# A change to a kernel

A Trainium2 kernel in raw Bass. Each change is traced through the code before it is run; then its result is given, and at the end why.

## The inputs

From the reference program:

~~~python
kernel_name = 'mk_adj_ffn_d1_adj_r2_494dba'
_drawn_inputs = setup_inputs
def setup_inputs(seed: int=0):
    np.random.seed(seed)
    _w = jnp.asarray
    def _rec_inputs():
        import jax
        import jax.numpy as jnp
        _gk = jax.random.key(seed)
        x = -0.0002928 + 1 * jax.random.normal(jax.random.fold_in(_gk, 1), (32, 256, 256), jnp.float32)
        _a = jax.random.bernoulli(jax.random.fold_in(_gk, 2), 0.0625, (32, 256, 256))
        adj = _a.astype(jnp.int32)
        return (x, adj)
    x, adj = _rec_inputs()
    def _L0_gnn_setup():
        import jax, jax.numpy as jnp
        import numpy as np
        NEG_SLOPE = 0.2
        key = jax.random.key(seed)
        k1, k2, k3, k4, k5 = jax.random.split(key, 5)
        B, N, H = (8, 512, 256)
        node_features = jax.random.normal(k1, (B, N, H), dtype=jnp.float32)
        adjacency_matrix = jax.random.randint(k2, (B, N, N), 0, 2, dtype=jnp.int32)
        scale = 1.0 / np.sqrt(2 * H)
        attn_w_src = jax.random.uniform(k3, (H,), jnp.float32, -scale, scale)
        attn_w_dst = jax.random.uniform(k4, (H,), jnp.float32, -scale, scale)
        attn_b = jax.random.uniform(k5, (1,), jnp.float32, -scale, scale)
        return {'node_features': node_features, 'adjacency_matrix': adjacency_matrix, 'attn_w_src': attn_w_src, 'attn_w_dst': attn_w_dst, 'attn_b': attn_b}
    _L0_gnn_all = _L0_gnn_setup()
    _L0_gnn_in = {k: v for k, v in _L0_gnn_all.items() if k in ('attn_w_src', 'attn_w_dst', 'attn_b')}
    del _L0_gnn_all
    def _L0_ffn_setup():
        import jax, jax.numpy as jnp
        import numpy as np
        H = 256
        FF = 4 * H
        E = 8
        K = 2
        B, S = (4, 2048)
        key = jax.random.key(seed)
        ks = jax.random.split(key, 4)
        s = 0.02
        return {'x': jax.random.normal(ks[0], (B, S, H), dtype=jnp.float32), 'Wg': jax.random.normal(ks[1], (H, E), dtype=jnp.float32) * s, 'bg': jnp.zeros((E,), dtype=jnp.float32), 'W1': jax.random.normal(ks[2], (E, H, FF), dtype=jnp.float32) * s, 'b1': jnp.zeros((E, FF), dtype=jnp.float32), 'W2': jax.random.normal(ks[3], (E, FF, H), dtype=jnp.float32) * s, 'b2': jnp.zeros((E, H), dtype=jnp.float32)}
    _L0_ffn_all = _L0_ffn_setup()
    _L0_ffn_in = {k: v for k, v in _L0_ffn_all.items() if k in ('Wg', 'bg', 'W1', 'b1', 'W2', 'b2')}
    del _L0_ffn_all
    return {'x': x, 'adj': adj, 'L0_gnn_attn_w_src': _L0_gnn_in['attn_w_src'], 'L0_gnn_attn_w_dst': _L0_gnn_in['attn_w_dst'], 'L0_gnn_attn_b': _L0_gnn_in['attn_b'], 'L0_ffn_Wg': _L0_ffn_in['Wg'], 'L0_ffn_bg': _L0_ffn_in['bg'], 'L0_ffn_W1': _L0_ffn_in['W1'], 'L0_ffn_b1': _L0_ffn_in['b1'], 'L0_ffn_W2': _L0_ffn_in['W2'], 'L0_ffn_b2': _L0_ffn_in['b2']}
def setup_inputs(seed=0):
    import zlib
    import numpy as np
    out = dict(_drawn_inputs(seed))
    spreads = {'L0_ffn_bg': (0.0, 0.1), 'L0_ffn_b1': (0.0, 0.35), 'L0_ffn_b2': (0.0, 0.1)}
    factors = {}
    for name, (base, spread) in spreads.items():
        noise = np.random.default_rng([zlib.crc32(name.encode()), seed]).standard_normal(out[name].shape)
        drawn = base * np.exp(spread * noise) if base else spread * noise
        out[name] = jnp.asarray(drawn.astype(out[name].dtype))
    for name, factor in factors.items():
        out[name] = (out[name] * factor).astype(out[name].dtype)
    return out
~~~

## The kernel

This version passes the check below. Parts that the changes do not touch are left out, as marked.

~~~python
from contextlib import ExitStack
import concourse.bass as bass
from concourse import mybir
F32 = mybir.dt.float32
F16 = mybir.dt.float16
BF16 = mybir.dt.bfloat16
I32 = mybir.dt.int32
ALU = mybir.AluOpType
ACT = mybir.ActivationFunctionType
AX = mybir.AxisListType
P = 128
GRAPHS = 32
N = 256
H = 256
E = 8
FF = 1024
RB = N // P
KT = H // P
FT = FF // P
TOKENS = GRAPHS * N
TRASH = P
TILE = 256
SUB = TILE // P
TILES = (2 * TOKENS) // TILE + E - 1
REGION = TOKENS + TILE
NULL_BASE = E * REGION
WORDS = H + 4
EPS = 1e-5
SLOPE = 0.2
BIG = 1e30
WSCALE = 256.0
MAGIC = 1597463007.0
U = 8
BATCH = 4
COLS = BATCH * RB
HALF = KT * FF
LN_STEPS = 13
STAGES = 40
class At:
    def __init__(self, unit, m, o):
        self.unit, self.m, self.o = unit, m, o
        self.i = unit * m + o
    def back(self, n):
        return At(self.unit, self.m, self.o - n)
    def slot(self, n):
        return self.o % n
    def turn(self, n):
        return (self.unit // n) * self.m + self.o // n
    def within(self, n):
        return not isinstance(self.i, int) or 0 <= self.i < n
def until(eng, sem, value):
    if not isinstance(value, int) or value > 0:
        eng.wait_ge(sem, value)
def capped(value, n):
    return min(value, n) if isinstance(value, int) else value
def build_gat_moe(nc, x, adj, w_src, w_dst, attn_b, w_gate, b_gate, w1, b1, w2, b2, out):
    rows = nc.dram_tensor("expert_rows", [NULL_BASE + TILE, WORDS], F32, kind="Internal").ap()
# ... lines 58 to 63 left out
    with ctx:
        def sb(name, shape, dt):
            return ctx.enter_context(nc.sbuf_tensor(name, shape, dt))[tuple(slice(0, n) for n in shape)]
        def sem(name):
            return ctx.enter_context(nc.semaphore(name))
        ctx.enter_context(nc.allow_non_contiguous_dma(reason="a few small vectors"))
        ctx.enter_context(nc.allow_low_precision(reason="places are whole numbers below 2^24"))
        W = sb("W", [P, E * 4 * HALF], F16)
        arena_at = [4 * 4 * HALF]
        def arena(words, dt=F32):
            a = arena_at[0]
            arena_at[0] += 2 * words
            assert arena_at[0] <= E * 4 * HALF
            v = W[:, a:a + 2 * words]
            return v if dt == F16 else v.bitcast(dt)
# ... lines 79 to 91 left out
        row_region = sb("row_region", [P, 2 * COLS * WORDS], F32)
# ... lines 93 to 111 left out
        before = sb("before", [P, P], BF16)
# ... lines 113 to 169 left out
        bank = [ctx.enter_context(nc.psum_tensor(f"bank{i}", [P, 512], F32)) for i in range(4)]
        o_ps = ctx.enter_context(nc.psum_tensor("o_ps", [P, RB, 512], F32))
        bank += [None, None] + [ctx.enter_context(nc.psum_tensor(f"bank{i}", [P, 512], F32)) for i in (6, 7)]
# ... lines 173 to 178 left out
        ad_ps = small[:, 0:RB * 2].rearrange("p (r a) -> p r a", r=RB)
        lg_ps = small[:, 16:16 + RB * E].rearrange("p (r e) -> p r e", r=RB)
        pre_ps = small[:, 64:64 + COLS * E].rearrange("p (c e) -> p c e", c=COLS)
        tot_ps = small[:, 128:128 + E]
        b1T_ps = small[:, 256:256 + E * FT]
        xT_ps = bank[0][:, :].rearrange("p (k n) -> p k n", k=KT)
        h_ps = [bank[1], bank[2], bank[3], bank[6]]
        h_ps = [b[:, :].rearrange("p (f n) -> p f n", f=2) for b in h_ps]
        y_ps = [o_ps[:, i, :].rearrange("p (s h) -> p s h", s=SUB) for i in range(2)]
        x_in = [sem(f"x_in{i}") for i in range(8)]
        adj_in = [sem(f"adj_in{i}") for i in range(4)]
        x2_stored = [sem(f"x2_stored{i}") for i in range(4)]
        scatter_done = [sem(f"scatter_done{i}") for i in range(8)]
        vectors_in = sem("vectors_in")
        const_steps = sem("const_steps")
        vconst_done = sem("vconst_done")
        trash_zeroed = sem("trash_zeroed")
        b1_turned = sem("b1_turned")
        b1_ready = sem("b1_ready")
        stats1_steps = sem("stats1_steps")
        stats2_steps = sem("stats2_steps")
        root_steps = sem("root_steps")
        nf_ready = sem("nf_ready")
        nfT_ready = sem("nfT_ready")
        nfT_copied = sem("nfT_copied")
        ad_ready = sem("ad_ready")
        ad_copied = sem("ad_copied")
        diag_ready = sem("diag_ready")
        mask_ready = sem("mask_ready")
        scores_ready = sem("scores_ready")
        rowmax_steps = sem("rowmax_steps")
        exp_ready = sem("exp_ready")
        e1T_ready = sem("e1T_ready")
        e2T_ready = sem("e2T_ready")
        e1T_copied = sem("e1T_copied")
        probsT_ready = sem("probsT_ready")
        attn_ready = sem("attn_ready")
        x2_steps = sem("x2_steps")
        xn_ready = sem("xn_ready")
        xnT_ready = sem("xnT_ready")
        xnT_copied = sem("xnT_copied")
        logits_ready = sem("logits_ready")
        logits_copied = sem("logits_copied")
        choose_steps = sem("choose_steps")
        prefix_ready = sem("prefix_ready")
        gate_exp = sem("gate_exp")
        place_steps = sem("place_steps")
        plan_steps = sem("plan_steps")
        padded = sem("padded")
        w_in = [sem(f"w_in{i}") for i in range(2)]
        w_hi = sem("w_hi")
        w_lo = sem("w_lo")
        xr_in = [sem(f"xr_in{i}") for i in range(2)]
        xT_ready = sem("xT_ready")
        xT_hi = sem("xT_hi")
        xT_lo = sem("xT_lo")
        hidden_ready = sem("hidden_ready")
        silu_ready = sem("silu_ready")
        parts_steps = sem("parts_steps")
        y_ready = sem("y_ready")
        ysum_ready = sem("ysum_ready")
        weight_steps = sem("weight_steps")
        yout_ready = sem("yout_ready")
        tok_copied = sem("tok_copied")
        added = sem("added")
        passed = {k: sem(f"passed_{k}") for k in ("pe", "act", "dve", "pool", "sp")}
        def settle(eng, who):
            eng.sem_inc(passed[who], 1)
        CONSTS = 21
        CHOOSE = 14
        PLACE = 13
        PLAN = 19
        def ticks(eng, tick):
            for k in range(U):
                tick(At(U, 0, k))
            with eng.Fori(1, GRAPHS // U) as m:
                for k in range(U):
                    tick(At(U, m, k))
            for k in range(GRAPHS, STAGES):
                tick(At(U, k // U, k % U))
        SPLIT_STEPS = 2 * ((E - 2 + 1) // 2) + 1
        TURNS = (TILES - SPLIT_STEPS) // 2 - 1
        assert SPLIT_STEPS + 2 * TURNS + 2 == TILES
        def steps(eng, step):
            for t in range(SPLIT_STEPS):
                step(At(2, 0, t))
            with eng.Fori(0, TURNS) as m:
                for o in range(2):
                    step(At(2, m, SPLIT_STEPS + o))
            for t in range(TILES - 2, TILES + 2):
                step(At(2, 0, t))
        def w_at(e, part):
            return (e * 4 + part) * HALF
        block = ctx.enter_context(nc.Block())
        @block.sync
        def _(sp):
            def load_x(g):
                if g.within(GRAPHS):
                    until(sp, x2_steps, 3 * (g.i - 7))
                    settle(sp, "sp")
                    sp.dma_start(xb[g.slot(8)], x_rows[bass.ds(g.i, 1)].rearrange("g p r h -> (g p) r h"))\
                        .then_inc(x_in[g.slot(8)], 16)
            def load_adj(g):
                if g.within(GRAPHS):
                    until(sp, mask_ready, g.i - 3)
                    settle(sp, "sp")
                    sp.dma_start(adjb[g.slot(4)], adj_rows[bass.ds(g.i, 1)].rearrange("g p r n -> (g p) r n"))\
                        .then_inc(adj_in[g.slot(4)], 16)
            def store_x2(g):
                if g.within(GRAPHS):
                    until(sp, x2_steps, 3 * (g.i + 1))
                    settle(sp, "sp")
                    sp.dma_start(out_rows[bass.ds(g.i, 1)].rearrange("g p r h -> (g p) r h"), x2[g.slot(4)])\
                        .then_inc(x2_stored[g.slot(4)], 16)
            def load_w(q):
                until(sp, w_lo, q - 1)
                src = w1_rows if q % 2 == 0 else w2_rows
                sp.dma_start(stage[q % 2][:, :].rearrange("p (k f) -> p k f", k=KT if q % 2 == 0 else FT),
                             src[q // 2]).then_inc(w_in[q % 2], 16)
            load_x(At(U, 0, 0))
            load_adj(At(U, 0, 0))
            sp.dma_start(w_sd[:, :, 0], w_src.rearrange("(k p) -> p k", p=P)).then_inc(vectors_in, 16)
            sp.dma_start(w_sd[:, :, 1], w_dst.rearrange("(k p) -> p k", p=P)).then_inc(vectors_in, 16)
            sp.dma_start(attn_b_sb[:, :], attn_b.rearrange("(a n) -> a n", a=1).to_broadcast((P, 1)))\
                .then_inc(vectors_in, 16)
            sp.dma_start(wg_sb[:, :, :], w_gate.rearrange("(k p) e -> p k e", p=P)).then_inc(vectors_in, 16)
            for r in range(RB):
                sp.dma_start(bg_sb[:, r, :], b_gate.rearrange("(a n) -> a n", a=1).to_broadcast((P, E)))\
                    .then_inc(vectors_in, 16)
            sp.dma_start(b1_rows[:, :], b1.rearrange("e (t p) -> (e t) p", p=P)).then_inc(vectors_in, 16)
            sp.dma_start(b2_sb[:, :, :].rearrange("p e h -> p (e h)"),
                         b2.rearrange("(a e) h -> a (e h)", a=1).to_broadcast((P, E * H))).then_inc(vectors_in, 16)
            def tick(k):
                store_x2(k.back(8))
                if not (isinstance(k.i, int) and k.i == 0):
                    load_x(k)
                g = k.back(3)
                if not (isinstance(g.i, int) and g.i == 0):
                    load_adj(g)
                if isinstance(k.i, int) and k.i == U - 1:
                    load_w(0)
                    load_w(1)
                    until(sp, vconst_done, 1)
                    sp.dma_start(out[TOKENS:TOKENS + TRASH, :], template[:, 0, 0:H]).then_inc(trash_zeroed, 16)
                if isinstance(k.i, int) and k.i == GRAPHS + 2:
                    until(sp, const_steps, CONSTS)
                    sp.dma_start(rows[NULL_BASE:NULL_BASE + TILE, :].rearrange("(s p) w -> p s w", p=P),
                                 template[:, :, :]).then_inc(padded, 16)
            ticks(sp, tick)
            load_w(2)
            load_w(3)
            until(sp, plan_steps, PLAN)
            for e in range(E):
                end = sp.value_load(region_end[0:1, e:e + 1], min_val=e * REGION, max_val=e * REGION + TOKENS)
                sp.dma_start(rows[bass.ds(end, TILE), :].rearrange("(s p) w -> p s w", p=P),
                             template[:, :, :]).then_inc(padded, 16)
            sp.wait_ge(padded, 16 * (E + 1))
            for s in scatter_done:
                sp.wait_ge(s, 64 * GRAPHS // 8)
            def step(t):
                if t.within(TILES):
                    base = sp.value_load(tile_base[0:1, bass.ds(t.i, 1)], min_val=0, max_val=NULL_BASE)
                    until(sp, xT_ready, t.i - 1)
                    until(sp, weight_steps, 2 * (t.i - 1))
                    until(sp, tok_copied, t.i - 1)
                    settle(sp, "sp")
                    sp.dma_start(xr[t.slot(2)][:, :, :],
                                 rows[bass.ds(base, TILE), :].rearrange("(s p) w -> p s w", p=P))\
                        .then_inc(xr_in[t.slot(2)], 16)
                if isinstance(t.i, int) and t.i < E - 2:
                    load_w(2 * (t.i + 2))
                    load_w(2 * (t.i + 2) + 1)
            steps(sp, step)
        @block.gpsimd
        def _(pool):
            done = [0]
            def const(ins):
                done[0] += 1
                ins.then_inc(const_steps, 1)
                pool.wait_ge(const_steps, done[0])
            const(nc.gpsimd.memset(ident[:, :], 0.0))
            const(nc.gpsimd.affine_select(out=ident[:, :], in_=ident[:, :], compare_op=ALU.not_equal, fill=1.0,
                                          base=0, pattern=[[-1, P]], channel_multiplier=1))
            const(nc.gpsimd.memset(ones[:, :], 1.0))
            const(nc.gpsimd.memset(minus_eye[:, :, :], 0.0))
            const(nc.gpsimd.affine_select(out=minus_eye[:, :, :], in_=minus_eye[:, :, :], compare_op=ALU.not_equal,
                                          fill=-1.0, base=0, pattern=[[P, RB], [-1, N]], channel_multiplier=1))
            for i in range(4):
                const(nc.gpsimd.memset(nf[i][:, :, H:H + 1], 1.0))
            const(nc.gpsimd.memset(ones_bf[:, :], 1.0))
            const(nc.gpsimd.memset(minus_big[:, :], 0.0))
            const(nc.gpsimd.affine_select(out=minus_big[:, :], in_=minus_big[:, :], compare_op=ALU.not_equal,
                                          fill=-BIG, base=0, pattern=[[-1, P]], channel_multiplier=1))
            const(nc.gpsimd.affine_select(out=before[:, :], in_=ones_bf[:, :], compare_op=ALU.is_gt, fill=0.0,
                                          base=0, pattern=[[1, P]], channel_multiplier=-1))
            const(nc.gpsimd.iota(rank[:, :, :], pattern=[[0, COLS], [-1, E]], base=E, channel_multiplier=0,
                                 allow_small_or_imprecise_dtypes=True))
            const(nc.gpsimd.iota(expert_no[:, :], pattern=[[1, E + 1]], base=0, channel_multiplier=0,
                                 allow_small_or_imprecise_dtypes=True))
            const(nc.gpsimd.iota(tile_no[:, :], pattern=[[1, TILES]], base=0, channel_multiplier=0,
                                 allow_small_or_imprecise_dtypes=True))
            const(nc.gpsimd.iota(free_at[:, :], pattern=[[REGION, E]], base=0, channel_multiplier=0,
                                 allow_small_or_imprecise_dtypes=True))
            const(nc.gpsimd.iota(coef[:, :], pattern=[[REGION, E + 1]], base=0, channel_multiplier=0,
                                 allow_small_or_imprecise_dtypes=True))
            const(nc.gpsimd.iota(rowbuf[:, :, H:H + 1].bitcast(I32), pattern=[[P, 2 * COLS], [0, 1]],
                                 base=-2 * BATCH * N, channel_multiplier=1))
            pool.wait_ge(vconst_done, 1)
            const(nc.gpsimd.iota(template[:, 0, H:H + 1].bitcast(I32), pattern=[[0, 1]], base=TOKENS,
                                 channel_multiplier=1))
            const(nc.gpsimd.iota(template[:, 1, H:H + 1].bitcast(I32), pattern=[[0, 1]], base=TOKENS,
                                 channel_multiplier=1))
            assert done[0] == CONSTS, done
            def normalise(g):
                if g.within(GRAPHS):
                    until(pool, root_steps, LN_STEPS * (g.i + 1))
                    until(pool, attn_ready, g.i - 3)
                    settle(pool, "pool")
                    p = g.slot(2)
                    for r in range(RB):
                        nc.gpsimd.tensor_scalar(nf[g.slot(4)][:, r, 0:H], xb[g.slot(8)][:, r, :],
                                                mv[p][:, r, 0:1], rstd[p][:, r:r + 1],
                                                ALU.subtract, ALU.mult).then_inc(nf_ready, 1)
            def spread(g):
                if g.within(GRAPHS):
                    until(pool, ad_copied, g.i + 1)
                    until(pool, scores_ready, g.i - 1)
                    settle(pool, "pool")
                    for j in range(RB):
                        nc.gpsimd.tensor_scalar(diag[g.slot(2)][:, j, :], ident[:, :], ad[g.slot(2)][:, j, 1:2], None,
                                                ALU.mult).then_inc(diag_ready, 1)
            def scatter(g):
                if g.within(GRAPHS):
                    until(pool, xn_ready, 2 * (g.i + 1))
                    until(pool, place_steps, PLACE * (g.turn(BATCH) + 1))
                    settle(pool, "pool")
                    for r in range(RB):
                        c = RB * g.slot(8) + r
                        for places in (slot_1, slot_2):
                            nc.gpsimd.indirect_dma_start(rows, bass.IndirectOffsetOnAxis(ap=places[:, c:c + 1], axis=0),
                                                         rowbuf[:, c, :], None).then_inc(scatter_done[g.slot(8)], 16)
            def tick(k):
                normalise(k)
                spread(k.back(1))
                scatter(k.back(8))
            ticks(pool, tick)
            for i, s in enumerate(x2_stored):
                pool.wait_ge(s, 16 * GRAPHS // 4)
            pool.wait_ge(trash_zeroed, 16)
            def step(t):
                v = t.back(2)
                if v.within(TILES):
                    until(pool, yout_ready, 2 * (v.i + 1))
                    until(pool, tok_copied, v.i + 1)
                    settle(pool, "pool")
                    for s in range(SUB):
                        nc.gpsimd.indirect_dma_start(
                            out, bass.IndirectOffsetOnAxis(ap=place_tok[v.slot(2)][:, s:s + 1], axis=0),
                            yout[v.slot(2)][:, s, :], None, compute_op=ALU.add).then_inc(added, 16)
                        until(pool, added, 16 * (SUB * v.i + s + 1))
                        settle(pool, "pool")
                if t.within(TILES):
                    until(pool, xr_in[t.slot(2)], 16 * (t.turn(2) + 1))
                    settle(pool, "pool")
                    nc.gpsimd.tensor_copy(place_tok[t.slot(2)][:, :], xr[t.slot(2)][:, :, H].bitcast(I32))\
                        .then_inc(tok_copied, 1)
            steps(pool, step)
        @block.scalar
        def _(sc):
            nc_act = nc.scalar.activation
            def exps(g):
                if g.within(GRAPHS):
                    until(sc, rowmax_steps, 5 * (g.i + 1))
                    until(sc, e2T_ready, g.i - 1)
                    for r in range(RB):
                        nc_act(e1[g.slot(2)][:, r, :], s_ps[:, r, :], ACT.Exp,
                               bias=ebias[g.slot(2)][:, 0, r:r + 1]).then_inc(exp_ready, 1)
                        nc_act(e2[g.slot(2)][:, r, :], s_ps[:, r, :], ACT.Exp,
                               bias=ebias[g.slot(2)][:, 1, r:r + 1], scale=SLOPE).then_inc(exp_ready, 1)
            def copy_nfT(g):
                if g.within(GRAPHS):
                    until(sc, nfT_ready, g.i + 1)
                    until(sc, ad_ready, g.i - 1)
                    nc_act(nfT[g.slot(2)], nfT_ps, ACT.Copy).then_inc(nfT_copied, 1)
            def copy_e1T(g):
                if g.within(GRAPHS):
                    until(sc, e1T_ready, g.i + 1)
                    until(sc, probsT_ready, g.i)
                    nc_act(e1T, e1T_ps, ACT.Copy).then_inc(e1T_copied, 1)
            def normalise2(g):
                if g.within(GRAPHS):
                    until(sc, root_steps, LN_STEPS * (g.i + 4))
                    until(sc, scatter_done[g.slot(8)], 64 * g.turn(8))
                    p = (g.o + 3) % 2
                    for r in range(RB):
                        nc_act(rowbuf[:, RB * g.slot(8) + r, 0:H], x2[g.slot(4)][:, r, :], ACT.Identity,
                               bias=shift2[p][:, r:r + 1], scale=rstd[p][:, RB + r:RB + r + 1]).then_inc(xn_ready, 1)
            def copy_xnT(g):
                if g.within(GRAPHS):
                    until(sc, xnT_ready, g.i + 1)
                    until(sc, logits_ready, g.i - 1)
                    nc_act(xnT[g.slot(2)], xnT_ps, ACT.Copy).then_inc(xnT_copied, 1)
            def gate(b):
                until(sc, choose_steps, CHOOSE * (b + 1))
                nc_act(gate_e[:, :], gate_e[:, :], ACT.Exp).then_inc(gate_exp, 1)
            def split_hi(q):
                until(sc, w_in[q % 2], 16 * (q // 2 + 1))
                if q // 2 >= 4:
                    sc.wait_ge(plan_steps, PLAN)
                    for s in x2_stored:
                        sc.wait_ge(s, 16 * GRAPHS // 4)
                a = w_at(q // 2, 2 * (q % 2))
                nc_act(W[:, a:a + HALF], stage[q % 2][:, :], ACT.Copy, scale=WSCALE).then_inc(w_hi, 1)
            def tick(k):
                normalise2(k.back(4))
                copy_nfT(k.back(1))
                exps(k.back(2))
                copy_xnT(k.back(4))
                copy_e1T(k.back(2))
                b = k.back(8)
                if k.o % BATCH == 0 and b.within(GRAPHS):
                    gate(b.turn(BATCH))
            sc.wait_ge(const_steps, 3)
            nc_act(gate_e[:, 0:1], ones[:, 0:1], ACT.Exp).then_inc(passed["act"], 1)
            sc.wait_ge(passed["act"], 1)
            ticks(sc, tick)
            for q in range(4):
                split_hi(q)
            def x_hi(t):
                if t.within(TILES):
                    until(sc, xT_ready, t.i + 1)
                    until(sc, hidden_ready, 4 * (t.i - 1))
                    nc_act(xTh[t.slot(2)][:, :, :], xT_ps, ACT.Copy).then_inc(xT_hi, 1)
            def silu(t):
                if t.within(TILES):
                    e = sc.value_load(tile_expert[0:1, bass.ds(t.i, 1)], min_val=0, max_val=E - 1)
                    for j in range(4):
                        until(sc, hidden_ready, 4 * t.i + j + 1)
                        until(sc, parts_steps, 2 * (4 * t.i + j - 1))
                        settle(sc, "act")
                        for f in range(2):
                            ins = nc_act(act[j % 2][:, f, :], h_ps[j][:, f, :], ACT.Silu,
                                         bias=b1T[:, bass.ds(e * FT + 2 * j + f, 1)], scale=1.0 / WSCALE)
                        ins.then_inc(silu_ready, 1)
            def weigh(t):
                if t.within(TILES):
                    until(sc, ysum_ready, t.i + 1)
                    until(sc, weight_steps, 2 * (t.i + 1))
                    until(sc, added, 32 * (t.i - 1))
                    for s in range(SUB):
                        nc_act(yout[t.slot(2)][:, s, :], ysum[t.slot(2)][:, s, :], ACT.Copy,
                               scale=place_w[t.slot(2)][:, s:s + 1]).then_inc(yout_ready, 1)
            sc.wait_ge(b1_ready, 1)
            sc.wait_ge(plan_steps, PLAN)
            nc_act(gate_e[:, 0:1], ones[:, 0:1], ACT.Silu).then_inc(passed["act"], 1)
            x_hi(At(2, 0, 0))
            def step(t):
                weigh(t.back(2))
                silu(t)
                x_hi(t.back(-1))
                if isinstance(t.i, int) and t.i < E - 2:
                    split_hi(2 * (t.i + 2))
                    split_hi(2 * (t.i + 2) + 1)
            steps(sc, step)
        @block.vector
        def _(dve):
# ... lines 545 to 556 left out
            def stats1(g):
                if g.within(GRAPHS):
                    until(dve, x_in[g.slot(8)], 16 * (g.turn(8) + 1))
                    until(dve, stats1_steps, 4 * g.i)
                    for r in range(RB):
                        v.bn_stats(stat1[:, r, :], xb[g.slot(8)][:, r, :]).then_inc(stats1_steps, 1)
                    until(dve, stats1_steps, 4 * g.i + 2)
                    until(dve, nf_ready, 2 * (g.i - 1))
                    settle(dve, "dve")
                    for r in range(RB):
                        v.bn_aggr(mv[g.slot(2)][:, r, :], stat1[:, r, :]).then_inc(stats1_steps, 1)
            def stats2(g):
                if g.within(GRAPHS):
                    until(dve, x2_steps, 3 * (g.i + 1))
                    until(dve, stats2_steps, 4 * g.i)
                    for r in range(RB):
                        v.bn_stats(stat2[:, r, :], x2[g.slot(4)][:, r, :]).then_inc(stats2_steps, 1)
                    until(dve, stats2_steps, 4 * g.i + 2)
                    settle(dve, "dve")
                    for r in range(RB):
                        v.bn_aggr(mv[(g.o + 3) % 2][:, RB + r, :], stat2[:, r, :]).then_inc(stats2_steps, 1)
# ... lines 578 to 581 left out
                def link(ins):
                    n[0] += 1
                    ins.then_inc(root_steps, 1)
                    until(dve, root_steps, LN_STEPS * k.i + n[0])
# ... lines 586 to 604 left out
            def mask(g):
                if g.within(GRAPHS):
                    until(dve, adj_in[g.slot(4)], 16 * (g.turn(4) + 1))
                    until(dve, scores_ready, g.i - 1)
                    v.tensor_tensor(noedge[g.slot(2)], adjb[g.slot(4)], minus_eye[:, :, :], ALU.is_equal)\
                        .then_inc(mask_ready, 1)
            def copy_ad(g):
                if g.within(GRAPHS):
                    until(dve, ad_ready, g.i + 1)
                    until(dve, rowmax_steps, 5 * (g.i - 1))
                    until(dve, diag_ready, 2 * (g.i - 1))
                    v.tensor_tensor(ad[g.slot(2)][:, :, :], ad_ps, ad_bias[:, :, :], ALU.add).then_inc(ad_copied, 1)
            def row_max(g):
                if not g.within(GRAPHS):
                    return
                n = [0]
                def link(ins):
                    n[0] += 1
                    ins.then_inc(rowmax_steps, 1)
                    until(dve, rowmax_steps, 5 * g.i + n[0])
                a = ad[g.slot(2)][:, :, 0]
                until(dve, ad_copied, g.i + 1)
                until(dve, scores_ready, g.i + 1)
                link(v.tensor_reduce(rmax[:, :], s_ps, AX.X, ALU.max))
                link(v.tensor_tensor(rz[:, :], rmax[:, :], a, ALU.add))
                link(v.scalar_tensor_tensor(out=rm[:, :], in0=rz[:, :], scalar=SLOPE, in1=rz[:, :],
                                            op0=ALU.mult, op1=ALU.max))
                until(dve, exp_ready, 4 * (g.i - 1))
                link(v.tensor_tensor(ebias[g.slot(2)][:, 0, :], a, rm[:, :], ALU.subtract))
                link(v.scalar_tensor_tensor(out=ebias[g.slot(2)][:, 1, :], in0=a, scalar=SLOPE, in1=rm[:, :],
                                            op0=ALU.mult, op1=ALU.subtract))
            def join(g):
                if g.within(GRAPHS):
                    until(dve, e2T_ready, g.i + 1)
                    until(dve, e1T_copied, g.i + 1)
                    until(dve, attn_ready, g.i - 1)
                    v.tensor_tensor(probsT[g.slot(2)], e2T_ps, e1T, ALU.max).then_inc(probsT_ready, 1)
            def residual(g):
                if g.within(GRAPHS):
                    until(dve, attn_ready, g.i + 1)
                    until(dve, x2_steps, 3 * g.i)
                    v.reciprocal(rinv[:, :], o_ps[:, :, H]).then_inc(x2_steps, 1)
                    until(dve, x2_steps, 3 * g.i + 1)
                    until(dve, x2_stored[g.slot(4)], 16 * g.turn(4))
                    until(dve, xn_ready, 2 * (g.i - 3))
                    for r in range(RB):
                        v.scalar_tensor_tensor(out=x2[g.slot(4)][:, r, :], in0=o_ps[:, r, 0:H], scalar=rinv[:, r:r + 1],
                                               in1=xb[g.slot(8)][:, r, :], op0=ALU.mult, op1=ALU.add)\
                            .then_inc(x2_steps, 1)
            def copy_logits(g):
                if g.within(GRAPHS):
                    until(dve, logits_ready, g.i + 1)
                    until(dve, choose_steps, CHOOSE * g.turn(BATCH))
                    c = RB * g.slot(BATCH)
                    v.tensor_tensor(lg[:, c:c + RB, :], lg_ps, bg_sb[:, :, :], ALU.add).then_inc(logits_copied, 1)
            def over_experts(a):
                return a.unsqueeze(2).to_broadcast((P, COLS, E))
            def choose(b):
                n = [0]
                def link(ins):
                    n[0] += 1
                    ins.then_inc(choose_steps, 1)
                    until(dve, choose_steps, CHOOSE * b + n[0])
                until(dve, logits_copied, BATCH * (b + 1))
                until(dve, place_steps, PLACE * b)
                link(v.tensor_reduce(top1[:, :], lg[:, :, :], AX.X, ALU.max))
                link(v.tensor_tensor(hit[:, :, :], lg[:, :, :], over_experts(top1[:, :]), ALU.is_equal))
                link(v.tensor_tensor(hit[:, :, :], hit[:, :, :], rank[:, :, :], ALU.mult))
                link(v.tensor_reduce(rank1[:, :], hit[:, :, :], AX.X, ALU.max))
                link(v.tensor_tensor(first[:, :, :], rank[:, :, :], over_experts(rank1[:, :]), ALU.is_equal))
                link(v.scalar_tensor_tensor(out=lg2[:, :, :].rearrange("p c e -> p (c e)"),
                                            in0=first[:, :, :].rearrange("p c e -> p (c e)"), scalar=-BIG,
                                            in1=lg[:, :, :].rearrange("p c e -> p (c e)"),
                                            op0=ALU.mult, op1=ALU.add))
                link(v.tensor_reduce(top2[:, :], lg2[:, :, :], AX.X, ALU.max))
                link(v.tensor_tensor(hit[:, :, :], lg2[:, :, :], over_experts(top2[:, :]), ALU.is_equal))
                link(v.tensor_tensor(hit[:, :, :], hit[:, :, :], rank[:, :, :], ALU.mult))
                link(v.tensor_reduce(rank2[:, :], hit[:, :, :], AX.X, ALU.max))
                link(v.tensor_tensor(second[:, :, :], rank[:, :, :], over_experts(rank2[:, :]), ALU.is_equal))
                until(dve, prefix_ready, b)
                link(v.tensor_tensor(sel[:, :, :], first[:, :, :], second[:, :, :], ALU.add))
                link(v.tensor_tensor(gate_e[:, :], top2[:, :], top1[:, :], ALU.subtract))
                link(v.tensor_scalar(gate_w1[:, :], rank1[:, :], 1.0, None, ALU.mult))
                assert n[0] == CHOOSE, n
            def place(b, half):
                n = [0]
                def link(ins):
                    n[0] += 1
                    ins.then_inc(place_steps, 1)
                    until(dve, place_steps, PLACE * b + n[0])
                mine = slice(half * COLS, (half + 1) * COLS)
                until(dve, gate_exp, b + 1)
                until(dve, prefix_ready, b + 1)
                link(v.tensor_tensor(slot_f[:, :, :], pre_ps, free_at[:, :].unsqueeze(1).to_broadcast((P, COLS, E)),
                                     ALU.add))
                link(v.tensor_tensor(free_at[:, :], tot_ps, free_at[:, :], ALU.add))
                link(v.tensor_tensor(slot_s[:, :, :], slot_f[:, :, :], first[:, :, :], ALU.mult))
                link(v.tensor_reduce(slot_1[:, mine], slot_s[:, :, :], AX.X, ALU.add))
                link(v.tensor_tensor(slot_s[:, :, :], slot_f[:, :, :], second[:, :, :], ALU.mult))
                link(v.tensor_reduce(slot_2[:, mine], slot_s[:, :, :], AX.X, ALU.add))
                link(v.tensor_copy(rowbuf[:, mine, H + 3], rank1[:, :]))
                link(v.tensor_scalar(gate_w1[:, :], gate_e[:, :], 1.0, None, ALU.add))
                link(v.reciprocal(gate_w1[:, :], gate_w1[:, :]))
                link(v.tensor_tensor(rowbuf[:, mine, H + 1], gate_e[:, :], gate_w1[:, :], ALU.mult))
                link(v.tensor_tensor(rowbuf[:, mine, H + 2], gate_w1[:, :], rowbuf[:, mine, H + 1], ALU.subtract))
                link(v.tensor_scalar(rowbuf[:, mine, H].bitcast(I32), rowbuf[:, mine, H].bitcast(I32),
                                     2 * BATCH * N, None, ALU.add))
                link(v.tensor_copy(top1[:, :], top2[:, :]))
                assert n[0] == PLACE, n
            def before_place(b, turn):
                for s in scatter_done[BATCH * (b % 2):BATCH * (b % 2) + BATCH]:
                    until(dve, s, 64 * turn)
            def tick(k):
                b = k.back(9)
                if k.o % BATCH == 1 and b.within(GRAPHS):
                    half = (b.o // BATCH) % 2
                    before_place(half, b.turn(8))
                    place(b.turn(BATCH), half)
                row_max(k.back(2))
                stats1(k)
                copy_logits(k.back(5))
                copy_ad(k.back(1))
                residual(k.back(3))
                stats2(k.back(3))
                roots(k)
                mask(k)
                b = k.back(8)
                if k.o % BATCH == 0 and b.within(GRAPHS):
                    choose(b.turn(BATCH))
                join(k.back(2))
            ticks(dve, tick)
            n = [0]
            def link(ins):
                n[0] += 1
                ins.then_inc(plan_steps, 1)
                dve.wait_ge(plan_steps, n[0])
            def over_tiles(a, width):
                return a.unsqueeze(1).to_broadcast((P, TILES, width))
            link(v.tensor_copy(region_end[:, :], free_at[:, :]))
            link(v.tensor_tensor(tiles_f[:, :], free_at[:, :], coef[:, 0:E], ALU.subtract))
            link(v.tensor_scalar(cnt_i[:, :], tiles_f[:, :], float(TILE - 1), None, ALU.add))
            link(v.tensor_scalar(tiles_i[:, :], cnt_i[:, :], TILE.bit_length() - 1, None, ALU.logical_shift_right))
            link(v.tensor_scalar(tiles_f[:, :], tiles_i[:, :], 1.0, None, ALU.max))
            link(v.tensor_tensor_scan(tile_end[:, :], ones[:, 0:E], tiles_f[:, :], 0.0, ALU.mult, ALU.add))
            link(v.tensor_tensor(tiles_f[:, :], tile_end[:, :], tiles_f[:, :], ALU.subtract))
            link(v.scalar_tensor_tensor(out=coef[:, 0:E], in0=tiles_f[:, :], scalar=-float(TILE), in1=coef[:, 0:E],
                                        op0=ALU.mult, op1=ALU.add))
            link(v.memset(coef[:, E:E + 1], 1e6))
            link(v.tensor_tensor(past[:, :, 0:E], over_tiles(tile_end[:, :], E),
                                 tile_no[:, :].unsqueeze(2).to_broadcast((P, TILES, E)), ALU.is_le))
            link(v.tensor_reduce(tile_e[:, :], past[:, :, 0:E], AX.X, ALU.add))
            link(v.tensor_scalar(tile_rank[:, :], tile_e[:, :], -1.0, float(E), ALU.mult, ALU.add))
            link(v.tensor_scalar(tile_expert[:, :], tile_e[:, :], float(E - 1), None, ALU.min))
            link(v.tensor_tensor(past[:, :, :], over_tiles(expert_no[:, :], E + 1),
                                 tile_e[:, :].unsqueeze(2).to_broadcast((P, TILES, E + 1)), ALU.is_equal))
            link(v.tensor_tensor(past[:, :, :], past[:, :, :], over_tiles(coef[:, :], E + 1), ALU.mult))
            link(v.tensor_reduce(tile_b[:, :], past[:, :, :], AX.X, ALU.add))
            link(v.scalar_tensor_tensor(out=tile_b[:, :], in0=tile_no[:, :], scalar=float(TILE), in1=tile_b[:, :],
                                        op0=ALU.mult, op1=ALU.add))
            link(v.tensor_scalar(tile_base[:, :], tile_b[:, :], float(NULL_BASE), None, ALU.min))
            link(v.tensor_copy(tile_b[:, 0:1], tile_no[:, 0:1]))
            assert n[0] == PLAN, n
            def split_lo(q):
                until(dve, w_hi, q + 1)
                a = w_at(q // 2, 2 * (q % 2))
                v.scalar_tensor_tensor(out=W[:, a + HALF:a + 2 * HALF], in0=stage[q % 2][:, :], scalar=WSCALE,
                                       in1=W[:, a:a + HALF], op0=ALU.mult, op1=ALU.subtract).then_inc(w_lo, 1)
            for q in range(4):
                split_lo(q)
            def x_lo(t):
                if t.within(TILES):
                    until(dve, xT_hi, t.i + 1)
                    v.tensor_tensor(xTl[t.slot(2)][:, :, :], xT_ps, xTh[t.slot(2)][:, :, :], ALU.subtract)\
                        .then_inc(xT_lo, 1)
            def parts(t):
                if t.within(TILES):
                    hi, lo = hid[t.slot(2)]
                    until(dve, y_ready, t.i - 1)
                    for j in range(4):
                        until(dve, silu_ready, 4 * t.i + j + 1)
                        pair = slice(2 * j, 2 * j + 2)
                        v.tensor_copy(hi[:, pair, :], act[j % 2][:, :, :]).then_inc(parts_steps, 1)
                        until(dve, parts_steps, 2 * (4 * t.i + j) + 1)
                        v.tensor_tensor(lo[:, pair, :], act[j % 2][:, :, :], hi[:, pair, :], ALU.subtract)\
                            .then_inc(parts_steps, 1)
            def sum_up(t):
                if t.within(TILES):
                    e = dve.value_load(tile_expert[0:1, bass.ds(t.i, 1)], min_val=0, max_val=E - 1)
                    until(dve, y_ready, t.i + 1)
                    until(dve, yout_ready, 2 * (t.i - 1))
                    v.scalar_tensor_tensor(out=ysum[t.slot(2)][:, :, :], in0=y_ps[t.slot(2)], scalar=1.0 / WSCALE,
                                           in1=b2_sb[:, bass.ds(e, 1), :].to_broadcast((P, SUB, H)),
                                           op0=ALU.mult, op1=ALU.add).then_inc(ysum_ready, 1)
            def weights(t):
                if t.within(TILES):
                    r = xr[t.slot(2)]
                    until(dve, xr_in[t.slot(2)], 16 * (t.turn(2) + 1))
                    until(dve, weight_steps, 2 * t.i)
                    v.scalar_tensor_tensor(out=place_q[:, :], in0=r[:, :, H + 3], scalar=tile_rank[:, bass.ds(t.i, 1)],
                                           in1=r[:, :, H + 2], op0=ALU.is_equal, op1=ALU.mult)\
                        .then_inc(weight_steps, 1)
                    until(dve, weight_steps, 2 * t.i + 1)
                    until(dve, yout_ready, 2 * (t.i - 1))
                    v.tensor_tensor(place_w[t.slot(2)][:, :], place_q[:, :], r[:, :, H + 1], ALU.add)\
                        .then_inc(weight_steps, 1)
            x_lo(At(2, 0, 0))
            def step(t):
                sum_up(t.back(2))
                parts(t)
                x_lo(t.back(-1))
                weights(t)
                if isinstance(t.i, int) and t.i < E - 2:
                    split_lo(2 * (t.i + 2))
                    split_lo(2 * (t.i + 2) + 1)
            steps(dve, step)
        @block.tensor
        def _(pe):
# ... lines 822 to 825 left out
            def turn_nf(g):
                if g.within(GRAPHS):
                    until(pe, nf_ready, 2 * (g.i + 1))
                    until(pe, nfT_copied, g.i)
                    for r in range(RB):
                        for k in range(KT):
                            ins = tp(nfT_ps[:, k, r * P:(r + 1) * P], nf[g.slot(4)][:, r, k * P:(k + 1) * P],
                                     ident[:, :])
                    ins.then_inc(nfT_ready, 1)
            def attend(g):
                if g.within(GRAPHS):
                    until(pe, probsT_ready, g.i + 1)
                    until(pe, x2_steps, 3 * g.i)
                    for r in range(RB):
                        for j in range(RB):
                            ins = mm(o_ps[:, r, 0:H + 1], probsT[g.slot(2)][:, j, r * P:(r + 1) * P],
                                     nf[g.slot(4)][:, j, 0:H + 1], start=(j == 0), stop=(j == RB - 1))
                    ins.then_inc(attn_ready, 1)
            def node_scores(g):
                if g.within(GRAPHS):
                    until(pe, nfT_copied, g.i + 1)
                    until(pe, ad_copied, g.i)
                    until(pe, logits_copied, g.i - 3)
                    if g.o % BATCH == 0:
                        until(pe, place_steps, PLACE * capped(g.back(8).turn(BATCH) + 1, GRAPHS // BATCH))
                    for r in range(RB):
                        for k in range(KT):
                            ins = mm(ad_ps[:, r, :], nfT[g.slot(2)][:, k, r * P:(r + 1) * P], w_sd[:, k, :],
                                     start=(k == 0), stop=(k == KT - 1))
                    ins.then_inc(ad_ready, 1)
            def edge_scores(g):
                if g.within(GRAPHS):
                    until(pe, diag_ready, 2 * (g.i + 1))
                    until(pe, mask_ready, g.i + 1)
                    until(pe, exp_ready, 4 * g.i)
                    for j in range(RB):
                        mm(s_ps[:, :, j * P:(j + 1) * P], ones[:, :],
                           diag[g.slot(2)][:, j, :].unsqueeze(1).to_broadcast((P, RB, P)), start=(j == 0), stop=False)
                    mm(s_ps, minus_big[:, :], noedge[g.slot(2)], start=False, stop=True).then_inc(scores_ready, 1)
            def turn_exps(g):
                if g.within(GRAPHS):
                    until(pe, exp_ready, 4 * (g.i + 1))
                    until(pe, e1T_copied, g.i)
                    until(pe, probsT_ready, g.i)
                    for src, dst, ready in ((e1, e1T_ps, e1T_ready), (e2, e2T_ps, e2T_ready)):
                        for r in range(RB):
                            for j in range(RB):
                                ins = tp(dst[:, j, r * P:(r + 1) * P], src[g.slot(2)][:, r, j * P:(j + 1) * P],
                                         ident[:, :])
                        ins.then_inc(ready, 1)
            def turn_xn(g):
                if g.within(GRAPHS):
                    until(pe, xn_ready, 2 * (g.i + 1))
                    until(pe, xnT_copied, g.i)
                    for r in range(RB):
                        for k in range(KT):
                            ins = tp(xnT_ps[:, k, r * P:(r + 1) * P],
                                     rowbuf[:, RB * g.slot(8) + r, k * P:(k + 1) * P], ident[:, :])
                    ins.then_inc(xnT_ready, 1)
            def gate_logits(g):
                if g.within(GRAPHS):
                    until(pe, xnT_copied, g.i + 1)
                    until(pe, ad_copied, capped(g.i + 4, GRAPHS))
                    until(pe, logits_copied, g.i)
                    for r in range(RB):
                        for k in range(KT):
                            ins = mm(lg_ps[:, r, :], xnT[g.slot(2)][:, k, r * P:(r + 1) * P], wg_sb[:, k, :],
                                     start=(k == 0), stop=(k == KT - 1))
                    ins.then_inc(logits_ready, 1)
            def count(b):
                until(pe, choose_steps, CHOOSE * b + 12)
                mm(pre_ps, before[:, :], sel[:, :, :], start=True, stop=False)
                for c in range(COLS - 1):
                    mm(pre_ps[:, c + 1:COLS, :], ones_bf[:, :],
                       sel[:, c:c + 1, :].to_broadcast((P, COLS - 1 - c, E)), start=False, stop=(c == COLS - 2))
                for c in range(COLS):
                    ins = mm(tot_ps, ones_bf[:, :], sel[:, c, :], start=(c == 0), stop=(c == COLS - 1))
                ins.then_inc(prefix_ready, 1)
            def tick(k):
                turn_nf(k.back(1))
                attend(k.back(3))
                node_scores(k.back(1))
                turn_xn(k.back(4))
                turn_exps(k.back(2))
                edge_scores(k.back(1))
                gate_logits(k.back(4))
                b = k.back(8)
                if k.o % BATCH == 0 and b.within(GRAPHS):
                    count(b.turn(BATCH))
            ticks(pe, tick)
            def turn_x(t):
                if t.within(TILES):
                    until(pe, xr_in[t.slot(2)], 16 * (t.turn(2) + 1))
                    until(pe, xT_lo, t.i)
                    for s in range(SUB):
                        for k in range(KT):
                            ins = tp(xT_ps[:, k, s * P:(s + 1) * P], xr[t.slot(2)][:, s, k * P:(k + 1) * P],
                                     ident[:, :])
                    ins.then_inc(xT_ready, 1)
# ... lines 925 to 959 left out
            def step(t):
                hidden(t)
                turn_x(t.back(-1))
                result(t.back(1))
            steps(pe, step)
_INS = ["x", "adj", "L0_gnn_attn_w_src", "L0_gnn_attn_w_dst", "L0_gnn_attn_b", "L0_ffn_Wg", "L0_ffn_bg",
        "L0_ffn_W1", "L0_ffn_b1", "L0_ffn_W2", "L0_ffn_b2"]
def kernel(**inputs):
# ... lines 968 to 973 left out
    for name in _INS:
        a = _np.ascontiguousarray(inputs[name])
        arrays[f"in_{name}_dram"] = a
        args.append(nc.dram_tensor(f"in_{name}_dram", a.shape, _mybir.dt.from_np(a.dtype), kind="ExternalInput").ap())
    out = nc.dram_tensor("out_0_dram", (TOKENS + TRASH, H), F32, kind="ExternalOutput").ap()
# ... lines 979 to 982 left out
~~~

## The check

Each version is built for the chip and then run in the instruction-level simulator with its race detector on. The run must end, and the outputs must be finite and agree with the reference within bounds. A version can fail by a data race, a semaphore race, a deadlock, NaN or inf, wrong values, a read of memory that it has not written, or a refusal by the build. The simulator fills memory that was never written with NaN and refuses most reads of bytes that still belong to an earlier tile.

## Change 1, to the kernel above

~~~diff
--- before.py
+++ after.py
@@ -222,6 +222,7 @@
         choose_steps = sem("choose_steps")
         prefix_ready = sem("prefix_ready")
         gate_exp = sem("gate_exp")
+        rows_free = sem("rows_free")
         place_steps = sem("place_steps")
         plan_steps = sem("plan_steps")
         padded = sem("padded")
@@ -338,8 +339,8 @@
             def step(t):
                 if t.within(TILES):
                     base = sp.value_load(tile_base[0:1, bass.ds(t.i, 1)], min_val=0, max_val=NULL_BASE)
+                    until(sp, weight_steps, 2 * (t.i - 1))
                     until(sp, xT_ready, t.i - 1)
-                    until(sp, weight_steps, 2 * (t.i - 1))
                     until(sp, tok_copied, t.i - 1)
                     settle(sp, "sp")
                     sp.dma_start(xr[t.slot(2)][:, :, :],
@@ -417,10 +418,16 @@
                         for places in (slot_1, slot_2):
                             nc.gpsimd.indirect_dma_start(rows, bass.IndirectOffsetOnAxis(ap=places[:, c:c + 1], axis=0),
                                                          rowbuf[:, c, :], None).then_inc(scatter_done[g.slot(8)], 16)
+            def free(g):
+                if g.within(GRAPHS):
+                    until(pool, scatter_done[g.slot(8)], 64 * (g.turn(8) + 1))
+                    pool.sem_inc(rows_free, 1)
             def tick(k):
                 normalise(k)
                 spread(k.back(1))
                 scatter(k.back(8))
+                free(k.back(8))
+            pool.sem_inc(rows_free, 8)
             ticks(pool, tick)
             for i, s in enumerate(x2_stored):
                 pool.wait_ge(s, 16 * GRAPHS // 4)
@@ -468,7 +475,7 @@
             def normalise2(g):
                 if g.within(GRAPHS):
                     until(sc, root_steps, LN_STEPS * (g.i + 4))
-                    until(sc, scatter_done[g.slot(8)], 64 * g.turn(8))
+                    until(sc, rows_free, g.i + 1)
                     p = (g.o + 3) % 2
                     for r in range(RB):
                         nc_act(rowbuf[:, RB * g.slot(8) + r, 0:H], x2[g.slot(4)][:, r, :], ACT.Identity,
@@ -654,7 +661,6 @@
             def copy_logits(g):
                 if g.within(GRAPHS):
                     until(dve, logits_ready, g.i + 1)
-                    until(dve, choose_steps, CHOOSE * g.turn(BATCH))
                     c = RB * g.slot(BATCH)
                     v.tensor_tensor(lg[:, c:c + RB, :], lg_ps, bg_sb[:, :, :], ALU.add).then_inc(logits_copied, 1)
             def over_experts(a):
@@ -666,7 +672,6 @@
                     ins.then_inc(choose_steps, 1)
                     until(dve, choose_steps, CHOOSE * b + n[0])
                 until(dve, logits_copied, BATCH * (b + 1))
-                until(dve, place_steps, PLACE * b)
                 link(v.tensor_reduce(top1[:, :], lg[:, :, :], AX.X, ALU.max))
                 link(v.tensor_tensor(hit[:, :, :], lg[:, :, :], over_experts(top1[:, :]), ALU.is_equal))
                 link(v.tensor_tensor(hit[:, :, :], hit[:, :, :], rank[:, :, :], ALU.mult))
@@ -681,7 +686,6 @@
                 link(v.tensor_tensor(hit[:, :, :], hit[:, :, :], rank[:, :, :], ALU.mult))
                 link(v.tensor_reduce(rank2[:, :], hit[:, :, :], AX.X, ALU.max))
                 link(v.tensor_tensor(second[:, :, :], rank[:, :, :], over_experts(rank2[:, :]), ALU.is_equal))
-                until(dve, prefix_ready, b)
                 link(v.tensor_tensor(sel[:, :, :], first[:, :, :], second[:, :, :], ALU.add))
                 link(v.tensor_tensor(gate_e[:, :], top2[:, :], top1[:, :], ALU.subtract))
                 link(v.tensor_scalar(gate_w1[:, :], rank1[:, :], 1.0, None, ALU.mult))
@@ -711,14 +715,10 @@
                                      2 * BATCH * N, None, ALU.add))
                 link(v.tensor_copy(top1[:, :], top2[:, :]))
                 assert n[0] == PLACE, n
-            def before_place(b, turn):
-                for s in scatter_done[BATCH * (b % 2):BATCH * (b % 2) + BATCH]:
-                    until(dve, s, 64 * turn)
             def tick(k):
                 b = k.back(9)
                 if k.o % BATCH == 1 and b.within(GRAPHS):
                     half = (b.o // BATCH) % 2
-                    before_place(half, b.turn(8))
                     place(b.turn(BATCH), half)
                 row_max(k.back(2))
                 stats1(k)
~~~

### Trace

1. The diff, hunk by hunk.
 - A new semaphore `rows_free` is declared after `gate_exp`.
 - On SP, in the expert `step`, `until(sp, weight_steps, ...)` and `until(sp, xT_ready, ...)` swap places.
 - On Pool, `free(g)` is added. It waits on `scatter_done[g.slot(8)]` and raises `rows_free` by 1. It is called after `scatter(k.back(8))`, and `pool.sem_inc(rows_free, 8)` precedes `ticks`.
 - On ACT, `normalise2` waits on `rows_free` at `g.i + 1` in place of `scatter_done`. It writes `rowbuf[.., 0:H]`.
 - On DVE, `copy_logits` loses its `choose_steps` wait (buffer `lg`).
 - `choose` loses `place_steps` (`first`, `second`, `top1`, `top2`, `rank1`, `gate_e`, `gate_w1`) and `prefix_ready` (`sel`).
 - `before_place` and its call go (`slot_1`, `slot_2`, `rowbuf` columns H to H+3).

2. SP swap. Both waits block the same queue before `settle` and the `dma_start`, so their conjunction is unchanged. Neither order lets the load go earlier, and no instruction stands between them that another engine needs. It closes.

3. `rows_free` arithmetic. `free` runs for graphs 0, 1, 2, ... in order, so after `free(f)` the value is 8 + f + 1.
 - `normalise2(g)` needs g + 1. Graphs 0 to 7 need 1 to 8, met by the first increment alone.
 - Graph 8 needs 9, which means `free(0)`. Graph 20 needs 21, which means `free(12)`. Graph 31 needs 32, which means `free(23)`.
 - Graph g and graph g − 8 share slot g mod 8, so the wait names the right previous user of `rowbuf[:, RB*slot + r]`.

4. Indices in `free`. In the first eight ticks `k.back(8).i` is −8 to −1, so `within` skips it.
 - In the loop with m = 1, k = 0 the offset is −8, so slot is 0, turn is 1 − 1 = 0 and the wait is 64. With m = 3, k = 7, offset −1 gives slot 7, turn 2 and wait 192.
 - In the tail, k = 39 is `At(8, 4, 7)`. Back by 8 it is graph 31, slot 7, turn 3, wait 256.
 - Each graph issues RB × 2 = 4 scatters of 16 on its slot, 64 per turn, so each wait asks for everything issued so far on that semaphore. The DMA page of the Trainium skill says only the full count means all data landed, and the full count is what is asked. The next four scatters on the slot are issued by Pool after this wait, so no later increment can help to meet it.

5. Can `rows_free` rise early, since `sem_inc` is not tied to a datapath instruction? The event it reports is the scatter completion, and the Pool queue has already blocked on `until(pool, scatter_done...)` before it. Pool compute instructions in flight are not what `rows_free` stands for. All increments come from one queue, each after the last, so no two unordered increments can meet one wait. Nothing clears it.

6. Does the added Pool wait make a cycle? Pool tick 8 runs `scatter(0)`, which waits for `PLACE * 1` place steps from DVE tick 9, and then `free(0)`, which waits only for DMAs already issued.
 - DVE reaches `place` at the head of tick 9. Up to there its printed needs from Pool are `nf_ready` and `diag_ready`. `row_max(6)` in tick 8 needs scores of graph 6, hence `spread(6)`, in Pool tick 7.
 - ACT `gate(0)` is in ACT tick 8, after `normalise2(4)`, which needs value 5, already given by the initial 8.
 - In general `normalise2(g)` in ACT tick g + 4 needs `free(g − 8)` in Pool tick g. That tick needs at most `place` in DVE tick g + 1 and `gate` in ACT tick g at latest, both before ACT tick g + 4.
 - At the last, `normalise2(31)` in ACT tick 35 needs Pool tick 31, which needs batch 5's place in DVE tick 29. Every dependency points back, so no ring forms.

7. `copy_logits` without its wait: can graph 4b's write of `lg` overtake `choose(b − 1)` reading it? `choose(b − 1)` is in DVE tick 4b + 4 and `copy_logits(4b)` in tick 4b + 5. Every `link` of `choose` is followed by `until(dve, choose_steps, CHOOSE * b + n[0])`, the fourteenth included, so DVE has waited for all reads before it leaves `choose`. The removed value, 14 × turn, is exactly that last wait's value.

8. `choose` without `place_steps`: `place(b − 1)` is in tick 4(b − 1) + 9 = 4b + 5, and `choose(b)` in tick 4b + 8. `link` in `place` waits up to 13b on the same queue. For b = 7, `place(6)` is in tick 33 and `choose(7)` in tick 36. The overwritten `first`, `second`, `rank1`, `top1` and `gate_w1` are therefore finished with.

9. `choose` without `prefix_ready`: PE's `count(b − 1)` reads `sel`, which `choose(b)` rewrites. `place(b − 1)` opens with `until(dve, prefix_ready, (b − 1) + 1)`, three ticks earlier on DVE. That is the removed value b, and `prefix_ready` rides on the last matmul of `count`; the TensorE page states matmuls complete in program order. The same `place` waits on `gate_exp`, so ACT is finished with `gate_e` too.

10. `before_place` removed is the hard one: `place(b)` rewrites `slot_1[:, mine]`, `slot_2[:, mine]` and `rowbuf[:, mine, H..H+3]`, last read by the scatters of batch b − 2, graphs 4b − 8 to 4b − 5. Is any chain left?
 - `place(b)` waits `prefix_ready` b + 1. `count(b)` waited for `choose_steps` 14b + 12, and `choose(b)` waited for `logits_copied` 4(b + 1).
 - That includes graph 4b + 3: `logits_ready`, then `xnT_copied`, `xnT_ready`, and `xn_ready` 2(4b + 4).
 - ACT's `normalise2(4b + 3)` had waited for `rows_free` ≥ 4b + 4, which is `free(4b − 5)`.
 - Pool runs `free` in order, so graphs 4b − 8 to 4b − 5 have all been waited out.
 - For b = 2: graph 11 needs value 12, `free(3)`, and batch 0 is graphs 0 to 3. For b = 7: graph 31 needs 32, `free(23)`, and batch 5 is graphs 20 to 23. The bound is exact, with each link a real semaphore wait.

11. `rowbuf` columns of the other half: scatters of batch b − 1 may still run while `place(b)` writes, but `mine` alternates between columns 0–7 and 8–15, so bytes are disjoint. `scatter(g)` still waits on `place_steps` for its own batch before reading.

12. Build side: one more semaphore leaves the total below the 256 on the core, of which some are reserved. `sem_inc` on Pool and register-valued waits are forms `settle` and other waits already use; the amount 8 is the only novelty, and the Trainium skill states no bar to it. The hidden parts of `roots` and `result` do not touch `rows_free` and do not decide these orders.

13. Weighing. The removed DVE waits are covered by earlier waits on the same queue, and the moved scatter wait reaches ACT and then DVE transitively. The riskiest access is `place(b)` overwriting `slot_1` while an indirect DMA reads it; `until(sc, rows_free, g.i + 1)` in `normalise2`, fed by `free`, closes it. The forecast is a pass.

Verdict before the run: it passes the check (chance of passing: 92 in 100).

### Result

The version passed the check.

## Why change 1 passed

A near version failed with a data race:

~~~text
RaceCondition: Single-core race (core 0)
WRITE(row_region) without proper synchronization with prior op READ(row_region) that updates scatter_done7 to 160, but this WRITE only waited on scatter_done7 >= 128. The prior op is SDMA packets on SWDGE queue 0 (qPoolDynamic) engines 0,1,2,3,4,5,6,7,8,9,10,11,12,13,14,15 (#93 on engine 0).
[cut]
~~~

From that version to this one:

~~~diff
--- before.py
+++ after.py
@@ -427,5 +427,5 @@
                 spread(k.back(1))
                 scatter(k.back(8))
-                free(k.back(9))
+                free(k.back(8))
             pool.sem_inc(rows_free, 8)
             ticks(pool, tick)
~~~

The riskiest edit moves the scatter wait off the writers: `normalise2` now trusts `until(sc, rows_free, g.i + 1)`, and `place` relies on it through `xn_ready`, the logits and `prefix_ready`. The count must mean "graph g − 8 has landed". `free(k.back(8))` keeps that exact: its first run in the loop, m = 1 and k = 0, is graph 0, and after `free(f)` the count is 8 + f + 1.

With `free(k.back(9))` that first run has index −1. `within` returns true for any index that is not an int, so `free` runs, waits for 64 × 0 and adds 1. The count is then one ahead: graph 31's value 32 is met by `free(22)`, before `free(23)` waits for 192. The last wait on slot 7 is then `free(15)`'s 128, which is the message's `scatter_done7 >= 128`. The value 160 is graph 23's second scatter, 128 + 32. The WRITE is likely `normalise2(31)`; the message does not name it.

Earlier graphs were likely covered by `spread` in a later Pool tick; `spread(31)`, the last, precedes `free(23)` in tick 32. The rule comes from the code, its effect from the message.

On a chip. No chip run of this version is shown, and a pass in the simulator leaves that open.

The trace in hindsight. The forecast was right. Steps 3, 4 and 10 decided it: `free(0)` gives 9, graph 31 needs 32 from `free(23)`, and place(7) inherits that wait. Recounted, these agree with the code, as do the waits 64, 192 and 256 and the ticks 29, 33 and 36. One claim is wrong: step 12 says that the Trainium skill states no bar to the amount 8, but its overview lists among the key constraints that compute semaphores increment by 1. Step 4 saw that the integer ticks skip negative graphs, but did not say that `within` cannot skip one inside `Fori`, which is what makes offset 8 essential. Step 12 also rested on things not printed: that the hidden parts of `roots` and `result` do not matter, and that `sem_inc` takes 8. The pass settles both for the simulator, and finds no deadlock from the added Pool wait of step 6.

To carry over. When per-slot completion waits are replaced by one running count, recount which event each value stands for at the loop's first trip, where a guard such as `within` lets a register index of −1 through, and at the last graph.
